# A change to a kernel

A Trainium2 kernel in Tile for eight cores. Each change is traced through the code before it is run; then its result is given, and at the end why.

## The inputs

From the reference program:

~~~python
kernel_name = 'mk_macaron_d1_jaxref_r8_86ccf9'
~~~

The reference program's inputs, by name, type and shape, before any split over the cores:

~~~text
L0_attn_hidden_states: bfloat16 [8, 256, 256]
L0_attn_Wq: bfloat16 [256, 256]
L0_attn_Wk: bfloat16 [256, 64]
L0_attn_Wv: bfloat16 [256, 64]
L0_attn_Wo: bfloat16 [256, 256]
L0_ffn_W_fc: bfloat16 [1024, 256]
L0_ffn_W_proj: bfloat16 [256, 1024]
~~~

## The kernel

This version passes the check below.

~~~python
import numpy as np
from contextlib import ExitStack
import ml_dtypes
from concourse import bass, mybir
from concourse.masks import make_identity
from concourse.replica_groups import PhysicalAddress, get_dma_mask_from_physical, logical_to_physical_core_id
BF = mybir.dt.bfloat16
F32 = mybir.dt.float32
ALU = mybir.AluOpType
ACTF = mybir.ActivationFunctionType
AX = mybir.AxisListType.X
ALL8 = ("core_a", "core_b", "hbm")
GROUPS = [list(range(8))]
EPS32 = float(np.finfo(np.float32).eps)
def input_shard_spec():
    return {
        "L0_attn_hidden_states": (ALL8, None, None),
        "L0_ffn_W_fc": (ALL8, None),
        "L0_ffn_W_proj": (None, ALL8),
    }
def rope_tables():
    freq = 1.0 / 10000.0 ** (np.arange(0, 8, 2, dtype=np.float32) / 8)
    ang = np.arange(256, dtype=np.float32)[None, :] * freq[:, None]
    cos, sin = np.cos(ang), np.sin(ang)
    tab = np.zeros((4, 32, 3, 256), np.float32)
    for e in range(8):
        c, s = cos[e // 2], sin[e // 2] * (1 if e % 2 else -1)
        tab[:, e, 0], tab[:, 16 + e, 0] = c, c
        tab[:, e, 1], tab[:, 16 + e, 1] = s, s
        tab[:, e, 2], tab[:, 16 + e, 2] = c, s
    tab[:, 8:16, 0] = 1.0
    tab[:, 8:16, 2] = 1.0
    return tab.reshape(128, 768).astype(ml_dtypes.bfloat16)
def kernel(tc, ins, outs):
    nc = tc.nc
    V, S, P, T = nc.vector, nc.scalar, nc.gpsimd, nc.tensor
    E = mybir.EngineType
    x_d, out = ins["L0_attn_hidden_states"], outs[0]
    table = nc.inline_tensor(rope_tables(), name="rope")
    with ExitStack() as es:
        one = es.enter_context(tc.sbuf_pool(name="one", bufs=1))
        psum = es.enter_context(tc.psum_pool(name="psum", bufs=2))
        def ps(tag, shape, dt=F32):
            return psum.tile(shape, dt, name=tag, tag=tag, bufs=dict(sc=4, mm=2, y=2)[tag])
        def sb(shape, dt, name):
            return one.tile(shape, dt, name=name)
        wfc = sb([128, 256], BF, "wfc")
        wpj = sb([128, 2, 128], BF, "wpj")
        x_in = sb([128, 2, 256], BF, "x_in")
        wq = sb([128, 2, 256], BF, "wq")
        wk = sb([128, 2, 64], BF, "wk")
        wv = sb([128, 2, 64], BF, "wv")
        wo = sb([128, 2, 256], BF, "wo")
        tab = sb([128, 3, 256], BF, "tab")
        cp = lambda ap: ap.rearrange("(c p) n -> p c n", p=128)
        nc.sync.dma_start(out=wfc[:], in_=ins["L0_ffn_W_fc"][:, :])
        nc.scalar.dma_start(out=wpj[:], in_=cp(ins["L0_ffn_W_proj"]))
        nc.sync.dma_start(out=x_in[:], in_=cp(x_d[0]))
        nc.sync.dma_start(out=wq[:], in_=cp(ins["L0_attn_Wq"]))
        nc.sync.dma_start(out=wk[:], in_=cp(ins["L0_attn_Wk"]))
        nc.sync.dma_start(out=wv[:], in_=cp(ins["L0_attn_Wv"]))
        for c in range(2):
            nc.sync.dma_start(out=wo[:, c, :], in_=ins["L0_attn_Wo"].rearrange("(b c e) n -> c b e n", c=2, e=16)[c])
        nc.sync.dma_start(out=tab[:], in_=table[:, :].rearrange("p (k s) -> p k s", k=3))
        es.enter_context(tc.manual_schedule(engines={E.PE, E.DVE, E.Activation, E.Pool}))
        S.preload_act_table_set("natural_log_exp_and_others")
        zero = sb([128, 512], BF, "zero")
        V.memset(zero[:], 0.0)
        blank = sb([128, 512], BF, "blank")
        def keep_warm(n):
            for _ in range(n):
                T.matmul(heat[:], lhsT=zero[:, 0:128], rhs=zero[:], start=True, stop=True)
        ident = sb([128, 128], BF, "ident")
        make_identity(nc, ident[:])
        ones = sb([128, 128], BF, "ones")
        mean1 = sb([128, 128], BF, "mean1")
        nsq = sb([128, 128], BF, "nsq")
        V.memset(ones[:], 1.0)
        V.memset(mean1[:], 1.0 / 256)
        V.memset(nsq[:], -1.0 / 128)
        wqx = sb([128, 2, 4, 4, 32], BF, "wqx")
        wkx = sb([128, 2, 2, 4, 32], BF, "wkx")
        wvc = sb([128, 2, 64], BF, "wvc")
        vaug = sb([128, 2, 4, 17], BF, "vaug")
        P.memset(wqx[:], 0.0)
        P.memset(wkx[:], 0.0)
        P.memset(vaug[:], 1.0)
        kz = sb([128, 4, 2, 128], BF, "kz")
        P.memset(kz[:], 0.0)
        eps = sb([128, 128], BF, "eps")
        eps_high = float(np.float32(1e-5).astype(ml_dtypes.bfloat16))
        ev1 = [sb([128, 8, 128], BF, f"ev1_{c}") for c in range(2)]
        ev2 = sb([128, 8, 256], BF, "ev2")
        w1l = [sb([128, 128], BF, f"w1l_{c}") for c in range(2)]
        w2l = sb([128, 256], BF, "w2l")
        def mm(shape, dt=F32):
            return ps("mm", shape, dt)
        def transpose2(dst, src, eng, w=128):
            tp = mm([128, 2, w], BF)
            for c in range(2):
                T.transpose(tp[:, c, :], src(c), ident[0:w, 0:w])
            (S.copy if eng is S else V.tensor_copy)(dst, tp[:])
        class Tern:
            def __init__(self, w3, name):
                self.w3 = w3
                self.sg, self.ab, self.sw, self.m = (sb([128, 64, 4], BF, f"{n}_{name}") for n in ("sg", "ab", "sw", "m"))
                self.q = sb([128, 256], BF, f"q_{name}")
                self.count = 64
                self.tot = sb([128, 4], F32, f"tot_{name}")
                self.sc = sb([128, 4], BF, f"sc_{name}")
                self.scb = self.sc[:].unsqueeze(1).to_broadcast([128, 64, 4])
            def act(self):
                S.activation(self.sg[:].rearrange("p e g -> p g e"), self.w3, ACTF.Sign)
                S.activation(self.ab[:].rearrange("p e g -> p g e"), self.w3, ACTF.Abs, scale=2.0)
            def total(self):
                V.tensor_reduce(self.tot[:], self.w3, axis=AX, op=ALU.add, apply_absolute_value=True)
            def act_sum(self):
                S.activation(self.sg[:].rearrange("p e g -> p g e"), self.w3, ACTF.Sign)
                for g in range(4):
                    S.activation(self.ab[:, :, g], self.w3[:, g, :], ACTF.Abs, scale=2.0, accum_out=self.tot[:, g:g + 1])
                self.count = 128
            def scale(self):
                V.tensor_scalar(self.sc[:], self.tot[:], 1.0 / self.count, 1e-8, op0=ALU.mult, op1=ALU.max)
            def signed(self):
                V.tensor_tensor(self.sw[:], self.sg[:], self.scb, op=ALU.mult)
            def mask(self):
                V.tensor_tensor(self.m[:], self.ab[:], self.scb, op=ALU.is_gt)
            def final(self, c):
                gs = slice(2 * c, 2 * c + 2)
                V.tensor_tensor(self.part(c).rearrange("p (g e) -> p e g", g=2), self.m[:, :, gs], self.sw[:, :, gs], op=ALU.mult)
            def part(self, c):
                return self.q[:, c * 128:(c + 1) * 128]
        fc = Tern(wfc[:].rearrange("p (g e) -> p g e", g=4), "fc")
        pj = Tern(wpj[:].rearrange("p c (g e) -> p (c g) e", g=2), "pj")
        xcT = sb([128, 2, 2, 128], BF, "xcT")
        xc = sb([128, 2, 256], BF, "xc")
        dg = sb([128, 2, 128], BF, "dg")
        class Ln1:
            def __init__(self, ck):
                self.ck = ck
                self.st, self.mv = sb([128, 6], F32, f"st_{ck}"), sb([128, 2], F32, f"mv_{ck}")
            def stats(self):
                V.bn_stats(self.st[:], x_in[:, self.ck, :])
            def aggr(self):
                V.bn_aggr(self.mv[:], self.st[:])
            def center(self):
                V.tensor_scalar(xc[:, self.ck, :], x_in[:, self.ck, :], self.mv[:, 0:1], None, op0=ALU.subtract)
            def floor(self):
                ve, c4 = sb([128, 1], F32, f"ve_{self.ck}"), sb([128, 1], F32, f"c4_{self.ck}")
                P.tensor_scalar(ve[:], self.mv[:, 1:2], 1e-5, None, op0=ALU.add)
                P.tensor_tensor(c4[:], ve[:], ve[:], op=ALU.mult)
                P.tensor_scalar(dg[:, self.ck, :], ident[:], c4[:], 1024 * EPS32, op0=ALU.mult, op1=ALU.mult)
            def flip(self, tag="mm"):
                tp = ps(tag, [128, 2, 128], BF)
                for c in range(2):
                    T.transpose(tp[:, c, :], xc[:, self.ck, c * 128:(c + 1) * 128], ident[:])
                return tp
            def take(self, tp, eng):
                (S.copy if eng is S else V.tensor_copy)(xcT[:, self.ck, :, :], tp[:])
        ln = [Ln1(0), Ln1(1)]
        cm = sb([128, 384], BF, "cm")
        def col_means():
            cps = mm([128, 384])
            for w_, o_, n_ in ((wq, 0, 256), (wk, 256, 64), (wv, 320, 64)):
                for c in range(2):
                    T.matmul(cps[:, o_:o_ + n_], lhsT=mean1[:], rhs=w_[:, c, :], start=c == 0, stop=c == 1)
            S.copy(cm[:], cps[:])
        cmq = cm[:, 0:256].rearrange("p (g j e) -> p j g e", g=4, j=4)
        cmk = cm[:, 256:320].rearrange("p (g e) -> p g e", g=4)
        def less(eng, dst, src, m):
            eng.tensor_tensor(dst, src, m, op=ALU.subtract)
        def prep_k(c):
            srk = wk[:, c, :].rearrange("p (g e) -> p g e", g=4)
            dst = wkx[:, :, c, :, :]
            less(P, dst[:, 0, :, 0:16], srk, cmk)
            less(P, dst[:, 0, :, 16:24], srk[:, :, 0:8], cmk[:, :, 0:8])
            for par in range(2):
                twice = lambda ap: ap[:, :, 1 - par:8:2].unsqueeze(2).to_broadcast([128, 4, 2, 4])
                less(P, dst[:, 1, :, :].rearrange("p g (k e) -> p g k e", k=2)[:, :, :, par:8:2], twice(srk), twice(cmk))
        src_q = lambda c: wq[:, c, :].rearrange("p (g j e) -> p j g e", g=4, j=4)
        def prep_q_top(c):
            less(V, wqx[:, c, :, :, 0:16], src_q(c), cmq)
        def prep_q_low(c):
            src = src_q(c)
            for par in range(2):
                less(P, wqx[:, c, :, :, 16 + par:24:2], src[:, :, :, 1 - par:8:2], cmq[:, :, :, 1 - par:8:2])
        def prep_v(c):
            less(V, wvc[:, c, :], wv[:, c, :], cm[:, 320:384])
        woc = sb([128, 2, 256], BF, "woc")
        wos = sb([128, 2], F32, "wos")
        def sum_o():
            V.tensor_reduce(wos[:], wo[:], axis=AX, op=ALU.add)
        def mean_o():
            V.tensor_scalar(wos[:], wos[:], 1.0 / 256, None, op0=ALU.mult)
        def center_o(c):
            V.tensor_scalar(woc[:, c, :], wo[:, c, :], wos[:, c:c + 1], None, op0=ALU.subtract)
        class Ffn:
            def __init__(self, xT, w, name):
                self.xT, self.w, self.name = xT, w, name
                self.r1, self.h, self.hh = (sb([128, 8, w], BF, f"{n}_{name}") for n in ("r1", "h", "hh"))
                self.z = {}
                self.vc = sb([w, 1], F32, f"ve_{name}"), sb([w, 1], F32, f"c4_{name}")
                self.lf = sb([w, 1], F32, f"fl_{name}"), sb([w, 1], F32, f"f_{name}")
                self.y, self.yc = None, [None] * 2
                self.x2q = sb([128, 2, w], BF, f"x2q_{name}")
            def cols(self, k):
                return slice(0, self.w) if k is None else slice(64 * k, 64 * k + 64)
            def rows(self, half):
                return slice(0, 8) if half is None else slice(4 * half, 4 * half + 4)
            def up(self, half, tag="mm", k=None):
                cs, rs = self.cols(k), self.rows(half)
                z = self.z[half, k] = ps(tag, [128, rs.stop - rs.start, cs.stop - cs.start])
                for r in range(rs.start, rs.stop):
                    for c in range(2):
                        T.matmul(z[:, r - rs.start, :], lhsT=ev1[c][:, r, :], rhs=self.xT[:, c, cs], start=c == 0, stop=c == 1)
            def relu(self, half, eng, k=None):
                dst, src = self.r1[:, self.rows(half), self.cols(k)], self.z[half, k][:]
                if eng is S:
                    S.activation(dst, src, ACTF.Relu)
                else:
                    V.tensor_scalar(dst, src, 0.0, None, op0=ALU.max)
            def times_self(self, eng, dst, src, half, k):
                at = (slice(None), self.rows(half), self.cols(k))
                if eng is S:
                    S.activation(dst[at], src[at], ACTF.Square)
                else:
                    eng.tensor_tensor(dst[at], src[at], src[at], op=ALU.mult)
            def square(self, half, eng=None, k=None):
                self.times_self(eng or V, self.h, self.r1, half, k)
            def square2(self, half, eng=None, k=None):
                self.times_self(eng or V, self.hh, self.h, half, k)
            def open_t(self, tag):
                self.y = ps(tag, [128, 2, self.w])
                T.matmul(self.y[:], lhsT=zero[:, 0:128], rhs=zero[:, 0:2 * self.w], start=True, stop=False)
            def down_t(self, half):
                for r in range(4 * half, 4 * half + 4):
                    for d in range(2):
                        T.matmul(self.y[:, d, :], lhsT=ev2[:, r, d * 128:(d + 1) * 128], rhs=self.h[:, r, :],
                                 start=False, stop=r == 7 and d == 1)
            def power_t(self, half, ck, tag):
                if half == 0:
                    self.ms = ps(tag, [128, self.w])
                    T.matmul(self.ms[:], lhsT=ones[:], rhs=dg[:, ck, :], start=True, stop=False)
                for r in range(4 * half, 4 * half + 4):
                    T.matmul(self.ms[:], lhsT=ones[:], rhs=self.hh[:, r, :], start=False, stop=r == 7)
            def squares(self, k=None, eng=P):
                cs = self.cols(k)
                eng.tensor_tensor(self.x2q[:, :, cs], self.xT[:, :, cs], self.xT[:, :, cs], op=ALU.mult)
            def variance(self, tag="sc"):
                self.vg = ps(tag, [self.w, 2])
                for c in range(2):
                    T.matmul(self.vg[:, 1:2], lhsT=self.x2q[:, c, :], rhs=mean1[:, 0:1], start=c == 0, stop=c == 1)
            def power(self, half):
                for r in range(4 * half, 4 * half + 4):
                    T.matmul(self.vg[:, 0:1], lhsT=self.hh[:, r, :], rhs=ones[:, 0:1], start=r == 0, stop=r == 7)
            def down(self, half, tag="y"):
                if self.y is None:
                    self.y = ps(tag, [self.w, 256])
                for r in range(4 * half, 4 * half + 4):
                    T.matmul(self.y[:], lhsT=self.h[:, r, :], rhs=ev2[:, r, :], start=r == 0, stop=r == 7)
            def down_part(self, c, q, first, last, tag):
                if first:
                    self.yc[c] = ps(tag, [self.w, 128])
                for r in (2 * q, 2 * q + 1):
                    T.matmul(self.yc[c][:], lhsT=self.h[:, r, :], rhs=ev2[:, r, c * 128:(c + 1) * 128], start=first and r == 2 * q, stop=last and r == 2 * q + 1)
            def add_part(self, c, dst, res):
                cs = slice(c * 128, c * 128 + 128)
                V.scalar_tensor_tensor(dst[:, cs], self.yc[c][:], self.f[:], res[:, cs], op0=ALU.mult, op1=ALU.add)
            def floor(self):
                ve, self.c4 = self.vc
                V.tensor_scalar(ve[:], self.vg[:, 1:2], 1e-5, None, op0=ALU.add)
                V.scalar_tensor_tensor(self.c4[:], ve[:], 4.0 * EPS32, ve[:], op0=ALU.mult, op1=ALU.mult)
            def factor_ln(self):
                S.activation(self.lf[0][:], self.vg[:, 0:1], ACTF.Ln, scale=4.0 / 1024, bias=self.c4[:])
            def factor_exp(self):
                l, self.f = self.lf
                S.activation(self.f[:], l[:], ACTF.Exp, scale=-0.5)
            def add(self, dst, res):
                V.scalar_tensor_tensor(dst, self.y[:], self.f[:], res, op0=ALU.mult, op1=ALU.add)
        u1 = sb([128, 2, 2, 128], BF, "u1")
        x1T = sb([128, 2, 2, 128], BF, "x1T")
        xnT = sb([128, 2, 2, 128], BF, "xnT")
        x1c = sb([128, 2, 2, 128], BF, "x1c")
        qsb = sb([128, 4, 256], BF, "qsb")
        f1 = [Ffn(xcT[:, ck, :, :], 128, f"1{ck}") for ck in range(2)]
        rows = {}
        def row_ln(key, src, **kw):
            l = rows[key] = sb([128, 128], F32, f"rl_{key}")
            S.activation(l[:], src, ACTF.Ln, **kw)
        def row_exp(key):
            f = sb([128, 128], F32, f"rf_{key}")
            S.activation(f[:], rows[key][:], ACTF.Exp, scale=-0.5)
            rows[key] = f[:].unsqueeze(1).to_broadcast([128, 2, 128])
        def f_ln(ck):
            row_ln(f"f{ck}", f1[ck].ms[:], scale=4.0 / 1024)
        def f_exp(ck):
            row_exp(f"f{ck}")
        def half_ffn(ck):
            V.tensor_tensor(u1[:, ck, :, :], f1[ck].y[:], rows[f"f{ck}"], op=ALU.mult)
        def residual(ck, eng):
            eng.tensor_tensor(x1T[:, ck, :, :], u1[:, ck, :, :], xcT[:, ck, :, :], op=ALU.add)
        sq, m2 = (sb([128, 2, 2, 128], BF, "sq"), sb([128, 2, 128], BF, "m2"))
        mps, e2 = [None, None], [None, None]
        def mean(ck, tag):
            mps[ck] = ps(tag, [128, 128])
            for c in range(2):
                T.matmul(mps[ck][:], lhsT=mean1[:], rhs=u1[:, ck, c, :], start=c == 0, stop=c == 1)
        def sq_x(ck, eng):
            if eng is S:
                S.activation(sq[:, ck, :, :], x1T[:, ck, :, :], ACTF.Square)
            else:
                eng.tensor_tensor(sq[:, ck, :, :], x1T[:, ck, :, :], x1T[:, ck, :, :], op=ALU.mult)
        def sq_mean(ck, eng):
            if eng is S:
                S.activation(m2[:, ck, :], mps[ck][:], ACTF.Square)
            else:
                V.tensor_tensor(m2[:, ck, :], mps[ck][:], mps[ck][:], op=ALU.mult)
        def var(ck, tag):
            e2[ck] = ps(tag, [128, 128])
            T.matmul(e2[ck][:], lhsT=eps[:], rhs=ones[:], start=True, stop=False)
            for c in range(2):
                T.matmul(e2[ck][:], lhsT=mean1[:], rhs=sq[:, ck, c, :], start=False, stop=False)
            T.matmul(e2[ck][:], lhsT=nsq[:], rhs=m2[:, ck, :], start=False, stop=True)
        def n_ln(ck):
            row_ln(f"n{ck}", e2[ck][:])
        def n_exp(ck):
            row_exp(f"n{ck}")
        def center_x(ck):
            V.tensor_tensor(x1c[:, ck, :, :], x1T[:, ck, :, :], mps[ck][:].unsqueeze(1).to_broadcast([128, 2, 128]), op=ALU.subtract)
        def norm_x(ck, eng):
            eng.tensor_tensor(xnT[:, ck, :, :], x1T[:, ck, :, :], rows[f"n{ck}"], op=ALU.mult)
        tabn = sb([128, 2, 1, 128], F32, "tabn")
        def table_q(ck, eng):
            eng.tensor_tensor(tabn[:, ck, 0, :], tab[:, 2, ck * 128:(ck + 1) * 128], rows[f"n{ck}"][:, 0, :], op=ALU.mult)
        kps, qps, vps = [None, None], [None, None], [None, None]
        def proj_k(ck, tag):
            kps[ck] = ps(tag, [128, 2, 128])
            for ab in range(2):
                for c in range(2):
                    T.matmul(kps[ck][:, ab, :], lhsT=wkx[:, ab, c, :, :], rhs=x1T[:, ck, c, :], start=c == 0, stop=c == 1)
        def proj_q(ck, n, *tags):
            qps[ck] = []
            for j0 in range(0, 4, n):
                t = ps(tags[j0 // n], [128, n, 128])
                for j in range(n):
                    for c in range(2):
                        T.matmul(t[:, j, :], lhsT=wqx[:, c, j0 + j, :, :], rhs=x1T[:, ck, c, :], start=c == 0, stop=c == 1)
                qps[ck].append(t)
        def proj_v(ck, tag):
            vps[ck] = ps(tag, [128, 64])
            for c in range(2):
                T.matmul(vps[ck][:], lhsT=xnT[:, ck, c, :], rhs=wvc[:, c, :], start=c == 0, stop=c == 1)
        def take_v(ck, eng):
            (S.copy if eng is S else V.tensor_copy)(vaug[:, ck, :, 0:16], vps[ck][:].rearrange("p (g e) -> p g e", g=4))
        ktmp, ksum = sb([128, 2, 2, 128], F32, "ktmp"), sb([128, 2, 128], F32, "ksum")
        def rope_k(ck):
            V.tensor_tensor(ktmp[:, ck, :, :], kps[ck][:], tab[:, 0:2, ck * 128:(ck + 1) * 128], op=ALU.mult)
        def sum_k(ck, eng):
            eng.tensor_tensor(ksum[:, ck, :], ktmp[:, ck, 0, :], ktmp[:, ck, 1, :], op=ALU.add)
        def norm_k(ck, g, eng):
            row = slice(32 * g, 32 * g + 32)
            eng.tensor_tensor(kz[row, g, ck, :], ksum[row, ck, :], rows[f"n{ck}"][row, 0, :], op=ALU.mult)
        def rope_q(ck, a=0, b=128):
            V.tensor_tensor(qsb[:, :, ck * 128 + a:ck * 128 + b], qps[ck][0][:, :, a:b], tabn[:, ck, :, a:b].to_broadcast([128, 4, b - a]), op=ALU.mult)
        CH = [(64 * i, 64) for i in range(4)]
        pt = [sb([128, 2, 4, 4, w], BF, f"pt_{i}") for i, (_, w) in enumerate(CH)]
        def score_mm(i, gs, ts, tag="sc"):
            s0, w = CH[i]
            g, m, t0, n = gs.start, gs.stop - gs.start, ts.start, ts.stop - ts.start
            t = ps(tag, [128, n, m, 4, w])
            for b in range(m):
                for k in range(n):
                    T.matmul(t[:, k, b, :, :], lhsT=kz[:, g + b, t0 + k, :], rhs=qsb[:, :, s0:s0 + w], start=True, stop=True)
            return t
        def score_exp(i, gs, ts, t):
            S.activation(pt[i][:, ts, gs, :, :], t[:], ACTF.Exp, scale=0.25)
        def score(i, gs, ts):
            score_exp(i, gs, ts, score_mm(i, gs, ts))
        o = [None] * 4
        every = [sb([128, 8, 256], BF, "every_0")] + [sb([64, 8, 256], BF, f"every_{i}") for i in (1, 2)]
        onT2, x2T2, x2, fin = ([sb(shape, dt, f"{n}_{f}") for f in range(2)] for n, shape, dt in (
            ("onT", [128, 2, 128], BF), ("x2T", [128, 2, 128], BF), ("x2", [128, 256], F32), ("fin", [128, 256], BF)))
        half_of = lambda t, i: t[s0_f(i)][:, :, CH[i][0] % 128:CH[i][0] % 128 + CH[i][1]]
        s0_f = lambda i: CH[i][0] // 128
        onT, x2T = [half_of(onT2, i) for i in range(4)], [half_of(x2T2, i) for i in range(4)]
        f2 = [Ffn(x2T2[f][:], 128, f"2{f}") for f in range(2)]
        def pv(i, tag="y"):
            o[i] = ps(tag, [128, 8, 17])
            for g in range(4):
                for b in range(2):
                    for tch in range(2):
                        T.matmul(o[i][:, 2 * g + b, :], lhsT=pt[i][:, tch, g, 2 * b:2 * b + 2, :].rearrange("p c s -> p (c s)"), rhs=vaug[:, tch, g, :], start=tch == 0, stop=tch == 1)
        def inv_o(i):
            rec = sb([128, CH[i][1] // 8], F32, f"rec_{i}")
            V.reciprocal(rec[:], o[i][:, :, 16])
            return rec
        def norm_o(i, rec):
            n = CH[i][1] // 8
            on = sb([128, n, 16], BF, f"on_{i}")
            V.tensor_tensor(on[:], o[i][:, :, 0:16], rec[:].unsqueeze(2).to_broadcast([128, n, 16]), op=ALU.mult)
            return on[:].rearrange("p h e -> p (h e)")
        def flip_o(i, onf, tag="mm"):
            tp = ps(tag, [128, 128], BF)
            T.transpose(tp[:], onf, ident[:])
            return tp
        def take_o(i, tp, eng=V):
            (S.copy if eng is S else V.tensor_copy)(onT[i], tp[:].rearrange("p (c s) -> p c s", c=2))
        def turn_o(i, onf):
            take_o(i, flip_o(i, onf))
        def proj_mm(i, tag="mm"):
            s0, w = CH[i]
            xp = ps(tag, [128, 2, w])
            for d in range(2):
                for c in range(2):
                    T.matmul(xp[:, d, :], lhsT=woc[:, c, d * 128:(d + 1) * 128], rhs=onT[i][:, c, :], start=c == 0, stop=c == 1)
            return xp
        def proj_add(i, xp):
            s0, w = CH[i]
            V.tensor_tensor(x2T[i], xp[:], x1c[:, s0 // 128, :, s0 % 128:s0 % 128 + w], op=ALU.add)
        def proj_t(i):
            proj_add(i, proj_mm(i))
        def proj(f, tag="y", eng=V):
            y2 = ps(tag, [128, 256])
            for c in range(2):
                T.matmul(y2[:], lhsT=onT2[f][:, c, :], rhs=wo[:, c, :], start=c == 0, stop=False)
            if eng is S:
                T.matmul(y2[:], lhsT=ident[:], rhs=x_in[:, f, :], start=False, stop=False)
            for c in range(2):
                T.matmul(y2[:, c * 128:(c + 1) * 128], lhsT=u1[:, f, c, :], rhs=ident[:], start=False, stop=c == 1)
            if eng is S:
                return lambda: S.copy(x2[f][:], y2[:])
            return lambda: V.tensor_tensor(x2[f][:], y2[:], x_in[:, f, :], op=ALU.add)
        good = sb([128, 2, 32], BF, "good")
        NF = 16
        bad, mine, seen, flag = sb([NF, 64], BF, "bad"), sb([NF, 32], BF, "mine"), sb([NF, 8, 32], BF, "seen"), sb([1, 1], F32, "flag")
        V.memset(mine[:], 0.0)
        def inside(i, rec):
            n = CH[i][1] // 8
            cs = slice(n * i, n * i + n)
            P.tensor_scalar(good[:, 0, cs], rec[:], 1e-25, None, op0=ALU.is_gt)
            P.tensor_scalar(good[:, 1, cs], rec[:], 1e25, None, op0=ALU.is_lt)
        def count(tag):
            tot = ps(tag, [NF, 64])
            T.matmul(tot[:], lhsT=ones[:, 0:NF], rhs=good[:].rearrange("p a n -> p (a n)"), start=True, stop=True)
            return tot
        def raise_flag(tot):
            V.tensor_scalar(bad[:], tot[:], 127.5, None, op0=ALU.is_lt, op1=ALU.add, accum_out=mine[:, 0:1])
        def any_flag():
            V.tensor_reduce(flag[:], seen[0:1, :, :], axis=mybir.AxisListType.XY, op=ALU.add)
        def load_flag():
            return nc.values_load(flag[:].bitcast(mybir.dt.int32), engines=[E.PE, E.DVE, E.Activation, E.Pool, E.SP], min_val=0, max_val=2 ** 31 - 1,
                                  skip_runtime_bounds_check_because="a count, as the bits of a float that is not negative")
        def exact():
            with tc.For_i(0, 4, 1) as g:
                one_g = bass.ds(g, 1)
                oes = ps("y", [128, 2, 4, 17])
                for ck in range(2):
                    for b in range(2):
                        sc = ps("sc", [128, 2, 256])
                        for c in range(2):
                            T.matmul(sc[:, c, :], lhsT=qsb[:, 2 * b + c, ck * 128:(ck + 1) * 128], rhs=kz[:, one_g, :, :].rearrange("p g t s -> p (g t s)"), start=True, stop=True)
                        top, pe, pT = ex_m[b], ex_p[b], ex_t[b]
                        V.tensor_reduce(top[:], sc[:], axis=AX, op=ALU.max)
                        V.tensor_scalar(top[:], top[:], -0.25, None, op0=ALU.mult)
                        tp = mm([128, 2, 2, 128], BF)
                        for c in range(2):
                            S.activation(pe[:, c, :], sc[:, c, :], ACTF.Exp, scale=0.25, bias=top[:, c:c + 1])
                            for t in range(2):
                                T.transpose(tp[:, c, t, :], pe[:, c, t * 128:(t + 1) * 128], ident[:])
                        V.tensor_copy(pT[:], tp[:])
                        for c in range(2):
                            for t in range(2):
                                T.matmul(oes[:, ck, 2 * c + b, :], lhsT=pT[:, c, t, :], rhs=vaug[:, t, one_g, :].rearrange("p g e -> p (g e)"), start=t == 0, stop=t == 1)
                    V.reciprocal(ex_r[:], oes[:, ck, :, 16])
                    V.tensor_tensor(ex_o[:, ck, :, one_g, :, :].rearrange("p c g b e -> p c (g b) e"), oes[:, ck, :, 0:16].rearrange("p (c b) e -> p c b e", c=2),
                                    ex_r[:].rearrange("p (c b) -> p c b", c=2).unsqueeze(3).to_broadcast([128, 2, 2, 16]), op=ALU.mult)
            for ck in range(2):
                transpose2(onT2[ck][:], lambda c: ex_o[:, ck, c, :, :, :].rearrange("p g b e -> p (g b e)"), V)
        ex_m, ex_r = [sb([128, 2], F32, f"ex_m{b}") for b in range(2)], sb([128, 4], F32, "ex_r")
        ex_o = sb([128, 2, 2, 4, 2, 16], BF, "ex_o")
        ex_p = [sb([128, 2, 256], BF, f"ex_p{b}") for b in range(2)]
        ex_t = [sb([128, 2, 2, 128], BF, f"ex_t{b}") for b in range(2)]
        with tc.collective(replica_groups=GROUPS, shared_outs=[ev1[0][:], ev1[1][:], ev2[:]], sems=2) as cc:
            a, b = cc.sems
            heat = ps("y", [128, 512])
            keep_warm(7)
            fc.act()
            fc.total()
            fc.scale()
            fc.signed()
            fc.mask()
            for c in range(2):
                fc.final(c)
            pj.act_sum()
            for c in range(2):
                tp = mm([128, 128], BF)
                T.transpose(tp[:], fc.part(c), ident[:])
                V.tensor_copy(w1l[c][:], tp[:])
            n1 = sum(cc.remote_dma_broadcast_einops(ev1[c][:], w1l[c][:], remote_sem=a, repeat="R p f -> S p R f") for c in range(2))
            P.memset(eps[:], 0.0)
            P.memset(eps[0:1, :], eps_high)
            P.memset(eps[32:33, :], 1e-5 - eps_high)
            pj.scale()
            pj.signed()
            ln[0].stats()
            pj.mask()
            for c in range(2):
                pj.final(c)
            ln[0].aggr()
            ln[0].center()
            keep_warm(2)
            transpose2(w2l[:].rearrange("p (c d) -> p c d", c=2), pj.part, S)
            n2 = cc.remote_dma_broadcast_einops(ev2[:], w2l[:], remote_sem=b, repeat="R p f -> S p R f")
            ln[0].take(ln[0].flip(), S)
            ln[1].stats()
            ln[1].aggr()
            ln[1].center()
            col_means()
            cc.wait_inc(a, n1, acquire=[ev1[0][:], ev1[1][:]])
            cc.wait_inc(b, n2, acquire=[ev2[:]])
        def blank_every():
            P.memset(blank[:], 0.0)
            for e in every:
                n = e.shape[0]
                nc.sync.dma_start(out=e[:].rearrange("p (a b) f -> p a (b f)", b=2), in_=blank[0:n, :].unsqueeze(1).to_broadcast([n, 4, 512]))
        low, high, both = slice(0, 2), slice(2, 4), slice(0, 2)
        t0, t1 = slice(0, 1), slice(1, 2)
        one_g = [slice(g, g + 1) for g in range(4)]
        recs, onf, tps, xps, evac = ([None] * 4 for _ in range(5))
        f1[1].open_t("sc")
        f1[0].up(0, "y")
        f1[0].relu(0, S)
        prep_q_top(0)
        ln[0].floor()
        turned = ln[1].flip("mm")
        ln[1].take(turned, V)
        f1[0].up(1, "sc")
        f1[0].relu(1, S)
        f1[0].open_t("y")
        f1[0].square(0, V)
        prep_v(1)
        f1[0].square(1, V)
        f1[0].square2(0, S)
        f1[1].up(1, "sc")
        f1[0].square2(1, V)
        f1[1].relu(1, V)
        f1[1].up(0, "y")
        f1[0].down_t(0)
        f1[1].relu(0, S)
        f1[0].power_t(0, 0, "mm")
        ln[1].floor()
        prep_q_top(1)
        f1[0].power_t(1, 0, "mm")
        prep_k(1)
        f1[1].square(0, S)
        f_ln(0)
        f1[0].down_t(1)
        f1[1].square(1, V)
        f_exp(0)
        f1[1].down_t(0)
        f1[1].square2(0, V)
        prep_k(0)
        f1[1].power_t(0, 1, "mm")
        half_ffn(0)
        f1[1].square2(1, S)
        mean(0, "sc")
        f1[1].power_t(1, 1, "mm")
        f_ln(1)
        residual(0, V)
        prep_v(0)
        center_x(0)
        sq_mean(0, S)
        proj_k(0, "mm")
        f1[1].down_t(1)
        f_exp(1)
        sq_x(0, V)
        var(0, "y")
        n_ln(0)
        rope_k(0)
        n_exp(0)
        prep_q_low(0)
        half_ffn(1)
        mean(1, "sc")
        prep_q_low(1)
        residual(1, V)
        proj_q(0, 4, "y")
        sq_mean(1, S)
        sq_x(1, V)
        var(1, "mm")
        table_q(0, V)
        sum_k(0, P)
        norm_k(0, 1, V)
        n_ln(1)
        norm_k(0, 0, P)
        rope_q(0, 64, 128)
        rope_q(0, 0, 64)
        proj_k(1, "sc")
        rope_k(1)
        norm_k(0, 3, P)
        norm_k(0, 2, P)
        sc1l0 = score_mm(1, low, t0, "sc")
        sc0h0 = score_mm(0, high, t0, "mm")
        n_exp(1)
        sum_k(1, P)
        sc1h0 = score_mm(1, high, t0, "mm")
        score_exp(1, low, t0, sc1l0)
        norm_k(1, 0, P)
        norm_x(0, V)
        score_exp(0, high, t0, sc0h0)
        center_x(1)
        sc0l0 = score_mm(0, low, t0, "sc")
        score_exp(1, high, t0, sc1h0)
        norm_k(1, 3, V)
        norm_k(1, 1, V)
        norm_x(1, V)
        norm_k(1, 2, P)
        proj_q(1, 4, "y")
        sc1l1 = score_mm(1, low, t1, "sc")
        proj_v(1, "mm")
        sc1h1 = score_mm(1, high, t1, "sc")
        sc0h1 = score_mm(0, high, t1, "sc")
        table_q(1, P)
        sum_o()
        rope_q(1, 64, 128)
        score_exp(0, low, t0, sc0l0)
        score_exp(1, low, t1, sc1l1)
        score_exp(1, high, t1, sc1h1)
        mean_o()
        proj_v(0, "mm")
        sc0l1 = score_mm(0, low, t1, "sc")
        score_exp(0, high, t1, sc0h1)
        score_exp(0, low, t1, sc0l1)
        sc30 = score_mm(3, one_g[0], both, "sc")
        take_v(1, V)
        sc33 = score_mm(3, one_g[3], both, "y")
        blank_every()
        take_v(0, V)
        pv(1, "sc")
        rope_q(1, 0, 64)
        recs[1] = inv_o(1)
        score_exp(3, one_g[3], both, sc33)
        score_exp(3, one_g[0], both, sc30)
        sc32 = score_mm(3, one_g[2], both, "mm")
        sc31 = score_mm(3, one_g[1], both, "sc")
        pv(0, "mm")
        onf[1] = norm_o(1, recs[1])
        score_exp(3, one_g[2], both, sc32)
        center_o(0)
        score_exp(3, one_g[1], both, sc31)
        inside(1, recs[1])
        tps[1] = flip_o(1, onf[1], "y")
        recs[0] = inv_o(0)
        sc21 = score_mm(2, one_g[1], both, "y")
        take_o(1, tps[1], V)
        sc22 = score_mm(2, one_g[2], both, "sc")
        sc20 = score_mm(2, one_g[0], both, "sc")
        inside(0, recs[0])
        sc23 = score_mm(2, one_g[3], both, "sc")
        onf[0] = norm_o(0, recs[0])
        center_o(1)
        tps[0] = flip_o(0, onf[0], "mm")
        xps[1] = proj_mm(1, "mm")
        score_exp(2, one_g[1], both, sc21)
        take_o(0, tps[0], V)
        score_exp(2, one_g[2], both, sc22)
        pv(3, "sc")
        xps[0] = proj_mm(0, "mm")
        score_exp(2, one_g[3], both, sc23)
        proj_add(1, xps[1])
        recs[3] = inv_o(3)
        inside(3, recs[3])
        proj_add(0, xps[0])
        f2[0].up(None, "mm", 1)
        onf[3] = norm_o(3, recs[3])
        f2[0].up(None, "mm", 0)
        f2[0].squares(0, V)
        f2[0].relu(None, V, 1)
        score_exp(2, one_g[0], both, sc20)
        tps[3] = flip_o(3, onf[3], "y")
        take_o(3, tps[3], V)
        pv(2, "y")
        f2[0].square(None, V, 1)
        f2[0].relu(None, S, 0)
        xps[3] = proj_mm(3, "mm")
        f2[0].squares(1, V)
        evac[0] = proj(0, "y", S)
        f2[0].square(None, S, 0)
        recs[2] = inv_o(2)
        f2[0].variance("mm")
        inside(2, recs[2])
        onf[2] = norm_o(2, recs[2])
        tps[2] = flip_o(2, onf[2], "sc")
        proj_add(3, xps[3])
        tot = count("sc")
        take_o(2, tps[2], V)
        f2[0].floor()
        f2[1].up(0, "sc", 1)
        f2[0].square2(None, S, 1)
        evac[0]()
        xps[2] = proj_mm(2, "y")
        f2[1].relu(0, S, 1)
        f2[0].down_part(1, 3, True, False, "sc")
        raise_flag(tot)
        proj_add(2, xps[2])
        f2[1].squares(0, V)
        f2[1].up(1, "y", 1)
        f2[0].square2(None, P, 0)
        f2[1].square(0, V, 1)
        f2[0].down_part(1, 2, False, False, "sc")
        f2[1].relu(1, S, 1)
        f2[1].square2(0, V, 1)
        f2[1].up(1, "y", 0)
        f2[1].up(0, "sc", 0)
        f2[1].relu(1, S, 0)
        f2[1].squares(1, P)
        pieces = [(0, 0, 128), (1, 0, 64), (1, 64, 64)]
        def send(cc, i):
            f, p0, n = pieces[i]
            return cc.remote_dma_broadcast_einops(every[i][:], fin[f][p0:p0 + n, :], remote_sem=cc.sems[i], repeat="R p f -> S p R f")
        def route(arm, rank):
            first = arm.logical - arm.logical % 8
            phys = lambda r: logical_to_physical_core_id(first + r, arm.node_id_4, trn_type="TRN2")
            return PhysicalAddress.from_phys(phys(0)), get_dma_mask_from_physical(phys(rank), phys(0))
        def store(i):
            f, p0, n = pieces[i]
            nc.sync.dma_start(out=out[:, f * 128 + p0:f * 128 + p0 + n, :].rearrange("r p d -> p r d"), in_=every[i][:])
        with tc.collective(replica_groups=GROUPS, shared_outs=[e[:] for e in every] + [seen[:]], sems=4) as cc:
            nf = cc.remote_dma_broadcast_einops(seen[:], mine[:], remote_sem=cc.sems[3], repeat="R p f -> S p R f")
            f2[1].relu(0, S, 0)
            f2[1].square(1, V, 1)
            f2[0].power(0)
            f2[0].power(1)
            f2[0].factor_ln()
            f2[0].down_part(1, 1, False, False, "sc")
            f2[1].square(1, V, 0)
            f2[1].variance("sc")
            f2[1].square2(1, P, 1)
            f2[1].floor()
            f2[0].down_part(0, 1, True, False, "mm")
            f2[1].square(0, V, 0)
            f2[0].down_part(0, 0, False, False, "mm")
            f2[0].down_part(1, 0, False, True, "sc")
            f2[0].factor_exp()
            f2[1].square2(1, S, 0)
            f2[0].down_part(0, 3, False, False, "mm")
            f2[0].down_part(0, 2, False, True, "mm")
            evac[1] = proj(1, "y", V)
            f2[1].down_part(0, 1, True, False, "y")
            f2[1].square2(0, S, 0)
            f2[0].add_part(1, fin[0], x2[0])
            f2[1].down_part(0, 0, False, False, "y")
            f2[1].power(0)
            f2[1].power(1)
            f2[0].add_part(0, fin[0], x2[0])
            f2[1].down_part(1, 1, True, False, "sc")
            f2[1].down_part(0, 3, False, False, "y")
            f2[1].down_part(1, 2, False, False, "sc")
            evac[1]()
            f2[1].down_part(0, 2, False, True, "y")
            f2[1].factor_ln()
            f2[1].factor_exp()
            f2[1].down_part(1, 3, False, False, "sc")
            f2[1].down_part(1, 0, False, True, "sc")
            f2[1].add_part(0, fin[1], x2[1])
            f2[1].add_part(1, fin[1], x2[1])
            for arm in tc.SwitchCoreId([E.Pool], n=256):
                rank = arm.logical % 8
                to, mask = route(arm, rank)
                for i, (f, p0, n) in enumerate(pieces):
                    cc.remote_dma(every[i][:, rank, :], fin[f][p0:p0 + n, :], remote_sem=cc.sems[i], pid=to.pnc, routing_id=to.rid, dma_engine_mask=mask)
                if rank == 0:
                    for i in range(3):
                        cc.wait_inc(cc.sems[i], sum(route(arm, r)[1].bit_count() for r in range(8)), acquire=[every[i][:]])
            cc.wait_inc(cc.sems[3], nf, acquire=[seen[:]])
        for i in range(3):
            store(i)
        any_flag()
        redo = load_flag()
        with tc.If(redo > 0):
            exact()
            for i in range(4):
                proj_t(i)
            for f in range(2):
                g = f2[f]
                g.y = None
                g.squares(None, V)
                for half in range(2):
                    g.up(half, "sc")
                    g.relu(half, S)
                    g.square(half)
                    g.square2(half)
                    g.down(half)
                g.variance()
                for half in range(2):
                    g.power(half)
                g.floor()
                g.factor_ln()
                g.factor_exp()
                proj(f)()
                g.add(fin[f][:], x2[f][:])
            with tc.collective(replica_groups=GROUPS, shared_outs=[e[:] for e in every], sems=3) as cc:
                ns = [send(cc, i) for i in range(3)]
                for i in range(3):
                    cc.wait_inc(cc.sems[i], ns[i], acquire=[every[i][:]])
            for i in range(3):
                store(i)
~~~

## The check

Each version is built for the chip and then run in the instruction-level simulator with its race detector on. The run must end, and the outputs must be finite and agree with the reference within bounds. A version can fail by a data race, a semaphore race, a deadlock, NaN or inf, wrong values, a read of memory that it has not written, or a refusal by the build. The simulator fills memory that was never written with NaN and refuses most reads of bytes that still belong to an earlier tile. Tile gives a tile its slot at its first write; tiles of one tag take their slots in the order in which the code first writes them, while other ready work may be reordered; a deadlock over slots is found when the kernel is built.

## Change 1, to the kernel above

~~~diff
--- before.py
+++ after.py
@@ -59,9 +59,9 @@
         nc.sync.dma_start(out=wq[:], in_=cp(ins["L0_attn_Wq"]))
         nc.sync.dma_start(out=wk[:], in_=cp(ins["L0_attn_Wk"]))
         nc.sync.dma_start(out=wv[:], in_=cp(ins["L0_attn_Wv"]))
+        nc.sync.dma_start(out=tab[:], in_=table[:, :].rearrange("p (k s) -> p k s", k=3))
         for c in range(2):
             nc.sync.dma_start(out=wo[:, c, :], in_=ins["L0_attn_Wo"].rearrange("(b c e) n -> c b e n", c=2, e=16)[c])
-        nc.sync.dma_start(out=tab[:], in_=table[:, :].rearrange("p (k s) -> p k s", k=3))
         es.enter_context(tc.manual_schedule(engines={E.PE, E.DVE, E.Activation, E.Pool}))
         S.preload_act_table_set("natural_log_exp_and_others")
         zero = sb([128, 512], BF, "zero")
@@ -121,10 +121,10 @@
                 self.count = 128
             def scale(self):
                 V.tensor_scalar(self.sc[:], self.tot[:], 1.0 / self.count, 1e-8, op0=ALU.mult, op1=ALU.max)
-            def signed(self):
-                V.tensor_tensor(self.sw[:], self.sg[:], self.scb, op=ALU.mult)
-            def mask(self):
-                V.tensor_tensor(self.m[:], self.ab[:], self.scb, op=ALU.is_gt)
+            def signed(self, gs=slice(0, 4)):
+                V.tensor_tensor(self.sw[:, :, gs], self.sg[:, :, gs], self.scb[:, :, gs], op=ALU.mult)
+            def mask(self, gs=slice(0, 4)):
+                V.tensor_tensor(self.m[:, :, gs], self.ab[:, :, gs], self.scb[:, :, gs], op=ALU.is_gt)
             def final(self, c):
                 gs = slice(2 * c, 2 * c + 2)
                 V.tensor_tensor(self.part(c).rearrange("p (g e) -> p e g", g=2), self.m[:, :, gs], self.sw[:, :, gs], op=ALU.mult)
@@ -143,8 +143,8 @@
                 V.bn_stats(self.st[:], x_in[:, self.ck, :])
             def aggr(self):
                 V.bn_aggr(self.mv[:], self.st[:])
-            def center(self):
-                V.tensor_scalar(xc[:, self.ck, :], x_in[:, self.ck, :], self.mv[:, 0:1], None, op0=ALU.subtract)
+            def center(self, eng):
+                eng.tensor_scalar(xc[:, self.ck, :], x_in[:, self.ck, :], self.mv[:, 0:1], None, op0=ALU.subtract)
             def floor(self):
                 ve, c4 = sb([128, 1], F32, f"ve_{self.ck}"), sb([128, 1], F32, f"c4_{self.ck}")
                 P.tensor_scalar(ve[:], self.mv[:, 1:2], 1e-5, None, op0=ALU.add)
@@ -487,34 +487,41 @@
             fc.act()
             fc.total()
             fc.scale()
-            fc.signed()
-            fc.mask()
-            for c in range(2):
-                fc.final(c)
+            left, right = slice(0, 2), slice(2, 4)
+            fc.signed(left)
+            fc.mask(left)
+            fc.signed(right)
+            fc.final(0)
+            fc.mask(right)
+            fc.final(1)
             pj.act_sum()
+            n1 = 0
             for c in range(2):
                 tp = mm([128, 128], BF)
                 T.transpose(tp[:], fc.part(c), ident[:])
                 V.tensor_copy(w1l[c][:], tp[:])
-            n1 = sum(cc.remote_dma_broadcast_einops(ev1[c][:], w1l[c][:], remote_sem=a, repeat="R p f -> S p R f") for c in range(2))
+                n1 += cc.remote_dma_broadcast_einops(ev1[c][:], w1l[c][:], remote_sem=a, repeat="R p f -> S p R f")
+                if c == 0:
+                    ln[0].stats()
+            ln[0].aggr()
+            ln[0].center(P)
+            pj.scale()
+            pj.signed()
+            pj.mask()
+            for c in range(2):
+                pj.final(c)
+            keep_warm(1)
+            for ck in range(2):
+                f1[ck].open_t("y")
+            transpose2(w2l[:].rearrange("p (c d) -> p c d", c=2), pj.part, S)
+            n2 = cc.remote_dma_broadcast_einops(ev2[:], w2l[:], remote_sem=b, repeat="R p f -> S p R f")
             P.memset(eps[:], 0.0)
             P.memset(eps[0:1, :], eps_high)
             P.memset(eps[32:33, :], 1e-5 - eps_high)
-            pj.scale()
-            pj.signed()
-            ln[0].stats()
-            pj.mask()
-            for c in range(2):
-                pj.final(c)
-            ln[0].aggr()
-            ln[0].center()
-            keep_warm(2)
-            transpose2(w2l[:].rearrange("p (c d) -> p c d", c=2), pj.part, S)
-            n2 = cc.remote_dma_broadcast_einops(ev2[:], w2l[:], remote_sem=b, repeat="R p f -> S p R f")
-            ln[0].take(ln[0].flip(), S)
             ln[1].stats()
+            ln[0].take(ln[0].flip(), V)
             ln[1].aggr()
-            ln[1].center()
+            ln[1].center(V)
             col_means()
             cc.wait_inc(a, n1, acquire=[ev1[0][:], ev1[1][:]])
             cc.wait_inc(b, n2, acquire=[ev2[:]])
@@ -527,7 +534,6 @@
         t0, t1 = slice(0, 1), slice(1, 2)
         one_g = [slice(g, g + 1) for g in range(4)]
         recs, onf, tps, xps, evac = ([None] * 4 for _ in range(5))
-        f1[1].open_t("sc")
         f1[0].up(0, "y")
         f1[0].relu(0, S)
         prep_q_top(0)
@@ -536,7 +542,6 @@
         ln[1].take(turned, V)
         f1[0].up(1, "sc")
         f1[0].relu(1, S)
-        f1[0].open_t("y")
         f1[0].square(0, V)
         prep_v(1)
         f1[0].square(1, V)
~~~

### Trace

1. The diff in order.
 - Loads: the `tab` DMA moves ahead of the two `wo` DMAs on the sync queue. Same SBUF tiles, same shapes.
 - `Tern.signed` and `Tern.mask` take a group slice `gs`, touching `sw`, `sg`, `scb`, `m`, `ab`.
 - `Ln1.center` takes an engine and writes `xc[:, ck, :]`.
 - First collective, fc: signed and mask run in halves `left`, `right`, with `final(0)` before `mask(right)`.
 - First collective, sends: `n1` is accumulated in the loop, one broadcast per `c`; `ln[0].stats()` falls inside the loop.
 - First collective, middle: `ln[0].center(P)` comes before the pj chain; `keep_warm(2)` becomes `keep_warm(1)`; `f1[0].open_t("y")` and `f1[1].open_t("y")` are added (PSUM tag `y`).
 - First collective, end: the `eps` memsets follow the `ev2` send; `ln[0].take` moves to V, `ln[1].center` to V.
 - Main body: `f1[1].open_t("sc")` and `f1[0].open_t("y")` are removed.

2. The `tab` DMA. Its readers are `rope_k` and `table_q`, far later, and the `wo` readers are `sum_o`, `center_o` and `proj`. Each tile keeps one writer set, and Tile generates the waits from tile accesses. Closed by the unchanged destinations.

3. Slices of `Tern`. `scb` is `[128, 64, 4]`; `self.scb[:, :, gs]` with `gs = slice(0, 2)` gives `[128, 64, 2]`, as do `sg` and `sw`. With the order signed(left), mask(left), signed(right), final(0), mask(right), final(1): final(0) reads `m[:, :, 0:2]` and `sw[:, :, 0:2]`, both written. final(1) reads 2:4, written by signed(right) and mask(right). The pj calls use the default `slice(0, 4)`. `fc.part(0)` and `fc.part(1)` are columns 0:128 and 128:256 of `q`, each written before its transpose. The values are complete.

4. `n1`. Before, a `sum` over two broadcasts; now 0 plus the first count plus the second. Both use `remote_sem=a`, and `cc.wait_inc(a, n1, ...)` waits for the total. A partial count cannot satisfy it, since the total needs both contributions. This closes.

5. Engines of `center`. `eng.tensor_scalar` on P reads `x_in` and `mv[:, 0:1]`, and writes `xc`, all SBUF. The Trainium skill's PSUM page forbids GpSimd only PSUM operands, and none occurs here. `mv` comes from `ln[0].aggr()` on V, printed before it; `flip` transposes `xc` after it. `ln[0].take(..., V)` copies a PSUM tile into SBUF on V, which may read PSUM. `eps` is first read by `var(0, "y")`, long after the moved memsets. All close.

6. The added `open_t("y")` calls. The lines are

 `return psum.tile(shape, dt, name=tag, tag=tag, bufs=dict(sc=4, mm=2, y=2)[tag])`

 `self.y = ps(tag, [128, 2, self.w])`

 with w = 128, so 1 KiB per partition, padded to one bank. The eight banks are split 4 `sc`, 2 `mm`, 2 `y`. Question: which tiles hold the two `y` slots, and when are they given back?

 First trip: `heat = ps("y", [128, 512])` is first written in `keep_warm(7)` and takes slot 0. Its last writer is now `keep_warm(1)`; no reader exists, so it is released there.
 Second: `f1[0].y` is first written by the zero matmul in `f1[0].open_t("y")`, and takes slot 1, still free.
 Third: `f1[1].y` is first written by `f1[1].open_t("y")`, and takes slot 0, which `heat` has left. So far the build can place everything.

7. When does slot 1 come free? `f1[0].y` is accessed by `f1[0].down_t(0)`, `f1[0].down_t(1)` and then by `half_ffn(0)`:

 `V.tensor_tensor(u1[:, ck, :, :], f1[ck].y[:], rows[f"f{ck}"], op=ALU.mult)`

 It is held until `half_ffn(0)` has run. Slot 0 is held in the same way by `f1[1].y` until `half_ffn(1)`, which is later still.

8. What is the fourth `y` tile? The first line of the main body after the collective is unchanged:

 `f1[0].up(0, "y")`

 In `up`, `z = self.z[half, k] = ps(tag, [128, 4, 128])`, 2 KiB, one bank of tag `y`. Its first write is the matmul for r = 0. It needs one of the two slots, both held.

9. Could either holder finish without that tile? For slot 1: `half_ffn(0)` needs `rows["f0"]` and the finished `f1[0].y`. `down_t(0)` reads `self.h[:, 0..3, :]`, written by `square(0)` from `r1`, which `f1[0].relu(0, S)` writes from `z[0, None]`. That is precisely the tile waiting for a slot. So the z tile waits for `half_ffn(0)`, `half_ffn(0)` waits for `down_t(0)`, and `down_t(0)` waits for z. A closed data cycle, independent of engine order.

 For slot 0: `half_ffn(1)` needs `f1[1].down_t(0)`, which needs `f1[1].h` rows 0 to 3, from `f1[1].up(0, "y")`. That is a later tile of the same tag, and tiles of one tag are first written in code order, so it stands behind `f1[0].up(0, "y")`. PE also has a manual schedule, which puts the first `up` ahead of every `down_t`. This second way out is shut too.

10. Compare the earlier arrangement, to be sure that the count differs. There `f1[1].open_t("sc")` used one of four `sc` slots; `y` held `heat`, then z of `f1[0].up(0, "y")`, released after `relu(0, S)`, and only then `f1[0].open_t("y")`, with `f1[1].up(0, "y")` beside it. At most one long-lived tile sat in `y`. Now two long-lived tiles sit there before the first `up`. The removed `sc` tile frees an `sc` slot, but no printed line moves `up(0, "y")` to `sc`.

11. Remaining places. The tag `mm`: two transposes of `fc`, then `transpose2`, `flip`, `col_means`, each drained by its copy. `w2l` and `ev2` are unchanged. Nothing there fails earlier.

12. Weighing. The slices, the split sends and the moved engines close on their own lines. The two accumulators opened in `y` take both of its slots and are released only by work that needs a third `y` tile. That holds on every schedule and is a cycle over slots, which is found when the kernel is built. The forecast is a deadlock before any number is produced.

Verdict before the run: it deadlocks (chance of passing: 3 in 100).

### Result

The version deadlocked.

~~~text
concourse.bass_interp.DeadlockException: Deadlock detected!
Tile y_317 (needed by I-318, InstMatmult from kernel.py::215) is waiting for a slot of tag 'y' (without tag= or offset=, a tile's tag is its name) of pool 'psum' (bufs=2); all of that tag's slots are held by y_288, y_290.
If the tiles on a line above must be live at the same time, raise bufs= for their tag or give some of them another tag.
Core 0, ins I-319, InstMatmult from kernel.py::215 deadlocked waiting for instruction I-318, InstMatmult from kernel.py::215 to start in instruction I-319
Core 0, ins I-320, InstMatmult from kernel.py::215 deadlocked waiting for instruction I-319, InstMatmult from kernel.py::215 to start in instruction I-320
Core 0, ins I-324, InstMatmult from kernel.py::215 deadlocked waiting for instruction I-319, InstMatmult from kernels/tile_own_a
~~~

## Trying a fix

Steps 6 to 9 found it: y_288 and y_290 are the two accumulators from `f1[ck].open_t("y")`, and y_317 is the z tile of `f1[0].up(0, "y")`, which I-318 writes. One repair is to leave `y` one slot for z tiles, so `f1[1].y` returns to `sc`.

~~~diff
--- before.py
+++ after.py
@@ -513,5 +513,5 @@
             keep_warm(1)
             for ck in range(2):
-                f1[ck].open_t("y")
+                f1[ck].open_t(("y", "sc")[ck])
             transpose2(w2l[:].rearrange("p (c d) -> p c d", c=2), pj.part, S)
             n2 = cc.remote_dma_broadcast_einops(ev2[:], w2l[:], remote_sem=b, repeat="R p f -> S p R f")
~~~

Both accumulators still open inside the collective. With `f1[0].y` in one `y` slot, the other passes from `heat` to the z tile of `f1[0].up(0, "y")`, and after its relu to that of `f1[1].up(0, "y")`. `f1[1].y` holds one of four `sc` slots, as in the passing kernel. No bank is added. The remaining risk is a fault in the split sends or the Pool `center` that the deadlock hid; their operands and counts look sound, so a pass is likely. Chance of passing: 93 in 100.

The patched version passed the check.

The run confirms that one accumulator in `y` and one in `sc` place every tile; the split sends and the Pool `center` passed only together with the rest, and the patched version was not run on a chip. The patch cures the cycle and keeps both early opens. It gives up only the `sc` slot that the change had freed. Moving `f1[0].y` to `sc` instead would also leave a `y` slot, but is untested.

## Why change 1 failed

A tile keeps its slot until its last access, so a tag must not be filled by tiles whose last access depends on an unplaced tile of that tag. The rule comes from the two `y` slots in the code and from the message. Before the change, `f1[1].y` sat in `sc` and `f1[0].y` opened after `f1[0].up(0, "y")`, leaving `y` a slot that a relu could free.

On a chip. The build stops while the instructions are being ordered, so no program exists and nothing reaches a chip.

The trace in hindsight. The forecast was right, by the real cause. Steps 6 to 9 decided it, and they hold. Step 6 said that `heat` gives its slot back without a reader; the message agrees, since `y_317` waits while the slots are held by two tiles that fit the accumulators.

One detail of step 1 is false: `ln[1].center` does not move to V, since the old `center` already ran on V; the change only names the engine. Step 4 is wrong to say that `cc.wait_inc` itself waits for the total: it declares the count, and this core's later reads and writes of the buffers in `acquire=` wait for it; that the total needs both contributions holds. Nothing in the forecast rests on either point. The patched version keeps the sliced `signed` and `mask`, the split sends, the `center` engines and the early `tab` load, and its pass bears out for the simulator what steps 2 to 5 conclude.

To carry over. When an accumulator's opening matmul is moved earlier or to another PSUM tag, count that tag's live tiles from there to the accumulator's last read, and check whether that read depends on a tile of the same tag not yet placed.
